# Codebook lookup, then three normalised attention layers over a batch of images

A Trainium2 kernel in Tile, and a series of changes to it. Each change is traced through the code, then its result is given.

Each image is handled by the generators stats0, stage1, rows2, stage2 and stage3, which issue instructions up to a yield. A heap always advances the generator with the smallest time, and each yielded weight moves that time on by length * step / total, so these numbers set the code order in which the images interleave. stage1 normalises a chunk, scores it against the codebook on TensorE, picks the nearest code on VectorE, adds its row by an indirect DMA, and applies block-local attention; stage2 is a softmax gate over all tokens and stage3 a linear attention with a layer norm. Chunks pass between stages through DRAM tiles, while SBUF and PSUM tiles share a few slots per tag. A tile keeps its slot until its last access, and tracked dependencies in code order become the semaphore waits.

## The inputs

The reference program's inputs, by name, type and shape:

~~~text
x: float32 [16, 64, 64, 256]
L0_conv_embeddings: float32 [256, 1024]
L1_conv_Wf: float32 [256, 32]
L1_conv_bf: float32 [32]
L1_conv_Wg: float32 [256, 32]
L1_conv_bg: float32 [32]
L1_conv_Wh: float32 [256, 256]
L1_conv_bh: float32 [256]
L2_conv_w1: float32 [256]
L2_conv_b1: float32 [1]
L2_conv_w2: float32 [256]
L2_conv_b2: float32 [1]
L2_conv_w3: float32 [256]
L2_conv_b3: float32 [1]
L3_conv_w_qkv: float32 [256, 384]
L3_conv_w_out: float32 [128, 256]
L3_conv_b_out: float32 [256]
L3_conv_gamma: float32 [256]
L3_conv_beta: float32 [256]
~~~

## The kernel

This version passes the check below.

~~~python
import heapq
from contextlib import ExitStack
import concourse.bass as bass
import concourse.tile as tile
from concourse import bass_isa, mybir
from concourse._compat import with_exitstack
from concourse.masks import make_identity
F32 = mybir.dt.float32
BF16 = mybir.dt.bfloat16
U32 = mybir.dt.uint32
AF = mybir.ActivationFunctionType
ALU = mybir.AluOpType
AX = mybir.AxisListType
P = 128
C = 256
NK = C // P
TOK = 4096
NT = TOK // P
CH = 4
NCHUNK = NT // CH
CW = CH * P
G = 32
GC = C // G
ROW = 64
CODES = 1024
CK = 32
HEADS = 4
DH = 32
URGENT = 3000
LAGR = 0.03
LAG2 = 0.2
LAG3 = 0.68
@with_exitstack
def kernel_body(
    ctx: ExitStack,
    tc: tile.TileContext,
    x, xT, emb, emb_rows, wf, bf, wg, bg, wh, bh,
    w1, b1, w2, b2, w3, b3,
    w_qkv, w_out, b_out, gamma, beta,
    out,
):
    nc = tc.nc
    nb = x.shape[0]
    ctx.enter_context(nc.allow_non_contiguous_dma(reason="small weight vectors"))
    const = ctx.enter_context(tc.tile_pool(name="const", bufs=1))
    xa = ctx.enter_context(tc.tile_pool(name="xa", bufs=8))
    xb = ctx.enter_context(tc.tile_pool(name="xb", bufs=5))
    s1p = ctx.enter_context(tc.tile_pool(name="s1p", bufs=2))
    s2p = ctx.enter_context(tc.tile_pool(name="s2p", bufs=1))
    s3p = ctx.enter_context(tc.tile_pool(name="s3p", bufs=2))
    wts = ctx.enter_context(tc.tile_pool(name="wts", bufs=1))
    small = ctx.enter_context(tc.tile_pool(name="small", bufs=2))
    dram = ctx.enter_context(tc.tile_pool(name="dram", bufs=2, space=bass.MemoryType.DRAM))
    ps_m = ctx.enter_context(tc.tile_pool(name="ps_m", bufs=4, space=bass.MemoryType.PSUM))
    ps_w = ctx.enter_context(tc.tile_pool(name="ps_w", bufs=2, space=bass.MemoryType.PSUM))
    def bank(name):
        return ps_m.tile([P, 512], F32, tag="pm", name=name)
    def wide(name):
        return ps_w.tile([P, 1024], F32, tag="pw", name=name)
    ident = const.tile([P, P], F32, name="ident")
    make_identity(nc, ident)
    def blocks(name, size, value):
        t = const.tile([P, P], F32, name=name)
        nc.gpsimd.memset(t, value)
        v = t.rearrange("p (g c) -> p g c", c=size)
        n = P // size
        nc.gpsimd.affine_select(
            out=v, in_=v, compare_op=ALU.is_ge, fill=0.0, base=0,
            pattern=[[-size, n], [0, size]], channel_multiplier=1,
        )
        nc.gpsimd.affine_select(
            out=v, in_=v, compare_op=ALU.is_ge, fill=0.0, base=size - 1,
            pattern=[[size, n], [0, size]], channel_multiplier=-1,
        )
        return t
    gmat = blocks("gmat", GC, 1.0 / GC)
    ngmat = const.tile([P, P], F32, name="ngmat")
    nc.vector.tensor_scalar(ngmat, gmat, -1.0, None, ALU.mult)
    dmat = const.tile([P, P], F32, name="dmat")
    nc.vector.tensor_tensor(dmat, ident, gmat, ALU.subtract)
    hmask = blocks("hmask", DH, 1.0)
    neg_mat = s1p.tile([P, P], F32, tag="t4", name="neg_mat", bufs=5)
    nc.vector.memset(neg_mat, -1.0)
    neg32 = const.tile([P, 32], F32, name="neg32")
    nc.vector.memset(neg32, -1.0)
    half = const.tile([P, 1], F32, name="half")
    nc.vector.memset(half, 0.5)
    mhalf = const.tile([P, 4], F32, name="mhalf")
    nc.vector.memset(mhalf, -0.5)
    eps5 = const.tile([P, 1], F32, name="eps5")
    nc.vector.memset(eps5, 1e-5)
    PARTS = 3
    ones3 = const.tile([P, P], BF16, name="ones3")
    nc.gpsimd.memset(ones3, 0.0)
    nc.gpsimd.memset(ones3[0:PARTS, :], 1.0)
    below = const.tile([P, PARTS - 1], F32, name="below")
    nc.gpsimd.memset(below, 1.0)
    nc.gpsimd.affine_select(
        out=below, in_=below, compare_op=ALU.is_ge, fill=0.0, base=-1,
        pattern=[[-1, PARTS - 1]], channel_multiplier=1,
    )
    def row_tile(name):
        t = const.tile([P, 2, C], BF16, name=name)
        nc.gpsimd.memset(t, 0.0)
        return t
    h_row, qv_row, x_row = row_tile("h_row"), row_tile("qv_row"), row_tile("x_row")
    def put_row(dst, v, weight, tag, plus=None):
        v3 = small.tile([P, NK, PARTS], F32, tag="v3", name=f"v3_{tag}")
        nc.scalar.copy(v3, v.unsqueeze(2).to_broadcast([P, NK, PARTS]))
        pb = bank(f"prow_{tag}")
        weight(pb[:PARTS, :C], v3, plus)
        row = small.tile([PARTS, C], F32, tag="prow", name=f"row_{tag}", bufs=1)
        nc.scalar.copy(row, pb[:PARTS, :C])
        for n in range(PARTS - 1):
            top = small.tile([PARTS, C], BF16, tag="ptop", name=f"top_{tag}_{n}", bufs=1)
            nc.gpsimd.tensor_copy(top, row)
            off = small.tile([PARTS, C], F32, tag="poff", name=f"off_{tag}_{n}", bufs=1)
            nc.gpsimd.tensor_tensor(off, top, below[0:PARTS, n : n + 1].to_broadcast([PARTS, C]), ALU.mult)
            nc.gpsimd.tensor_tensor(row, row, off, ALU.subtract)
        nc.gpsimd.tensor_copy(dst[0:PARTS, :, :], row.unsqueeze(1).to_broadcast([PARTS, 2, C]))
    def by_weight(w):
        def make(out, v3, plus):
            for k in range(NK):
                nc.tensor.matmul(
                    out, lhsT=v3[:, k, :], rhs=w[:, k, :], start=(k == 0), stop=(plus is None and k == NK - 1),
                    skip_group_check=True,
                )
            for k in range(NK if plus is not None else 0):
                nc.tensor.matmul(
                    out[:, k * P : (k + 1) * P], lhsT=plus[:, k, :], rhs=ident, start=False, stop=(k == NK - 1),
                    skip_group_check=True,
                )
        return make
    def by_identity(out, v3, plus):
        for k in range(NK):
            nc.tensor.matmul(out[:, k * P : (k + 1) * P], lhsT=v3[:, k, :], rhs=ident, start=True, stop=True)
    e_raw = s2p.tile([P, NK, CODES], F32, tag="x0b", name="e_raw", bufs=2)
    nc.sync.dma_start(out=e_raw, in_=emb.rearrange("(k p) n -> p k n", p=P))
    e2 = const.tile([P, NK, CODES], F32, name="e2")
    nc.scalar.mul(e2, e_raw, 2.0)
    e_sq = s2p.tile([P, NK, CODES], F32, tag="x2b", name="e_sq", bufs=2)
    nc.vector.tensor_tensor(e_sq, e_raw, e_raw, ALU.mult)
    ne2 = const.tile([P, CODES], F32, name="ne2")
    for hf in range(2):
        pe = bank(f"pe_{hf}")
        for k in range(NK):
            nc.tensor.matmul(
                pe, lhsT=neg_mat, rhs=e_sq[:, k, hf * 512 : (hf + 1) * 512],
                start=(k == 0), stop=(k == NK - 1),
            )
        nc.scalar.copy(ne2[:, hf * 512 : (hf + 1) * 512], pe)
    def load_wfg(t):
        nc.sync.dma_start(out=t[:, :, 0:CK], in_=wf.rearrange("(k p) n -> p k n", p=P))
        nc.sync.dma_start(out=t[:, :, CK : 2 * CK], in_=wg.rearrange("(k p) n -> p k n", p=P))
    w_src = w_qkv.rearrange("(k p) (s n) -> p k s n", p=P, s=3)
    gam = s3p.tile([P, C], F32, tag="v2", name="gam", bufs=5)
    nc.scalar.dma_start(out=gam, in_=gamma.rearrange("(o n) -> o n", o=1).to_broadcast([P, C]))
    def centred(src, name):
        t = const.tile([P, 2, C], F32, name=name)
        nc.scalar.dma_start(out=t[:, 0, :], in_=src)
        m = small.tile([P, 1], F32, tag="cen", name=f"cen_{name}")
        nc.vector.tensor_reduce(m, t[:, 0, :], AX.X, ALU.add)
        nc.vector.tensor_scalar(m, m, -1.0 / C, None, ALU.mult)
        nc.vector.tensor_scalar(t[:, 0, :], t[:, 0, :], m, None, ALU.add)
        nc.vector.tensor_tensor(t[:, 1, :], t[:, 0, :], gam, ALU.mult)
        return t
    wo2 = centred(w_out, "wo2")
    bo2 = centred(b_out.rearrange("(o n) -> o n", o=1).to_broadcast([P, C]), "bo2")
    nc.vector.tensor_scalar(bo2, bo2, float(DH ** 0.5 / HEADS), None, ALU.mult)
    bfg = const.tile([P, 1], F32, name="bfg")
    for n, v in enumerate((bf, bf, bg, bg)):
        nc.scalar.dma_start(out=bfg[n * CK : (n + 1) * CK, :], in_=v.rearrange("(n o) -> n o", o=1))
    bh3 = const.tile([P, NK, PARTS], F32, name="bh3")
    for n in range(PARTS):
        nc.scalar.dma_start(out=bh3[:, :, n], in_=bh.rearrange("(k p) -> p k", p=P))
    one = const.tile([P, 1], F32, name="one")
    nc.vector.memset(one, 1.0)
    bet = const.tile([P, NK], F32, name="bet")
    nc.scalar.dma_start(out=bet, in_=beta.rearrange("(k p) -> p k", p=P))
    wrow_raw = const.tile([P, NK, 4], F32, name="wrow_raw")
    for n, w in enumerate((w1, w2, w3)):
        nc.scalar.dma_start(out=wrow_raw[:, :, n : n + 1], in_=w.rearrange("(k p o) -> p k o", p=P, o=1))
    wrow_n = const.tile([P, NK, P], F32, name="wrow_n")
    nc.vector.memset(wrow_n, 0.0)
    brow = const.tile([P, 1], F32, name="brow")
    nc.vector.memset(brow, 0.0)
    for n, bias in enumerate((b1, b2, b3)):
        for j in range(4):
            col = 32 * j + n
            nc.scalar.dma_start(out=brow[col : col + 1, :], in_=bias.rearrange("(n o) -> n o", o=1))
    attn = []
    for n in range(2):
        t = const.tile([P, CH, P], F32, name=f"attn_{n}")
        nc.vector.memset(t, 0.0)
        attn.append(t)
    m8s = []
    for n in range(4):
        t = const.tile([P, 8], F32, name=f"m8_{n}")
        nc.vector.memset(t, 3.0e38)
        m8s.append(t)
    def stats_tile(name):
        return small.tile([P, NK, NCHUNK, 6], F32, tag="gn_st", name=name, bufs=3)
    def chunk_stats(st, xt, ch):
        for k in range(NK):
            nc.vector.bn_stats(st[:, k, ch, :], xt[:, k, :])
    def gn_finish(st, kind, b):
        tag = f"{kind}_{b}"
        mv = small.tile([P, NK, 2], F32, tag="gn_mv", name=f"mv_{tag}")
        for k in range(NK):
            nc.vector.bn_aggr(mv[:, k, :], st[:, k, :, :].rearrange("p c s -> p (c s)"))
        mean = mv[:, :, 0]
        pg = bank(f"pg_{tag}")
        nc.tensor.matmul(pg[:, 0:NK], lhsT=dmat, rhs=mean, start=True, stop=True)
        nc.tensor.matmul(pg[:, NK : 2 * NK], lhsT=ngmat, rhs=mean, start=True, stop=True)
        d2 = small.tile([P, NK], F32, tag="gn_d", name=f"d_{tag}")
        nc.scalar.activation(d2, pg[:, 0:NK], AF.Square)
        pv = bank(f"pv_{tag}")
        nc.tensor.matmul(pv[:, 0:NK], lhsT=gmat, rhs=mv[:, :, 1], start=True, stop=False)
        nc.tensor.matmul(pv[:, 0:NK], lhsT=gmat, rhs=d2, start=False, stop=True)
        scale = small.tile([P, NK], F32, tag=f"gn_s{kind}", name=f"s_{tag}", bufs=3)
        nc.scalar.activation(scale, pv[:, 0:NK], AF.Identity, bias=eps5)
        nmean = small.tile([P, NK], F32, tag=f"gn_nm{kind}", name=f"nm_{tag}", bufs=3)
        nc.scalar.copy(nmean, pg[:, NK : 2 * NK])
        nc.gpsimd.tensor_tensor(scale, scale, mhalf[:, 0:NK], ALU.pow)
        nbias = small.tile([P, NK], F32, tag=f"gn_nb{kind}", name=f"nb_{tag}", bufs=3)
        nc.gpsimd.tensor_tensor(nbias, nmean, scale, ALU.mult)
        return scale, nmean, nbias
    def scaled(t, scale, engine):
        for k in range(NK):
            v = t[:, k]
            if engine is nc.scalar:
                nc.scalar.activation(v, v, AF.Copy, scale=scale[:, k : k + 1])
            else:
                engine.tensor_scalar(v, v, scale[:, k : k + 1], None, ALU.mult)
    norm0 = {}
    def stats0(b):
        tag = f"s0_{b}"
        st = stats_tile(f"st_{tag}")
        src = xT[b].rearrange("(k p) n -> p k n", p=P)
        for ch in range(NCHUNK):
            xt = xb.tile([P, NK, CW], F32, tag="xb", name=f"xs_{tag}_{ch}")
            nc.sync.dma_start(out=xt, in_=src[:, :, ch * CW : (ch + 1) * CW])
            chunk_stats(st, xt, ch)
            yield 1.5
        with tc.high_priority(offset=URGENT):
            norm0[b] = gn_finish(st, "n0", b)
        yield 2
    x2_d, norm2 = {}, {}
    def stage1(b):
        tag = f"s1_{b}"
        scale, _, nbias = norm0.pop(b)
        src = xT[b].rearrange("(k p) n -> p k n", p=P)
        tok = x[b].rearrange("(t p) c -> p t c", p=P)
        xt, xc, xn, nx2, pxt = {}, {}, {}, {}, {}
        def load(ch):
            xt[ch] = xa.tile([P, NK, CW], F32, tag="xa", name=f"xt_{tag}_{ch}")
            nc.sync.dma_start(out=xt[ch], in_=src[:, :, ch * CW : (ch + 1) * CW])
        def tokens(ch):
            xc[ch] = s1p.tile([P, CH, C], F32, tag="xc", name=f"xc_{tag}_{ch}")
            nc.sync.dma_start(out=xc[ch], in_=tok[:, ch * CH : (ch + 1) * CH, :])
        def norm(ch):
            xn[ch] = s1p.tile([P, NK, CW], F32, tag="xn", name=f"xn_{tag}_{ch}")
            sq = s1p.tile([P, NK, CW], F32, tag="t4", name=f"sq_{tag}_{ch}", bufs=5)
            for k in range(NK):
                nc.scalar.activation(
                    xn[ch][:, k, :], xt[ch][:, k, :], AF.Identity, bias=nbias[:, k : k + 1], scale=scale[:, k : k + 1]
                )
                nc.scalar.activation(
                    sq[:, k, :], xt[ch][:, k, :], AF.Square, bias=nbias[:, k : k + 1], scale=scale[:, k : k + 1]
                )
            px = bank(f"px_{tag}_{ch}")
            for t in range(CH):
                for k in range(NK):
                    nc.tensor.matmul(
                        px[32 * t : 32 * t + 32, :P], lhsT=neg32, rhs=sq[:, k, t * P : (t + 1) * P],
                        start=(k == 0), stop=(k == NK - 1),
                    )
            xrow = small.tile([P, P], F32, tag="xrow", name=f"xrow_{tag}_{ch}", bufs=1)
            nc.scalar.copy(xrow, px[:, :P])
            pxt[ch] = bank(f"pxt_{tag}_{ch}")
            nc.tensor.transpose(pxt[ch][:, :P], xrow, ident)
        def norm_rows(ch):
            px = pxt.pop(ch)
            nx2[ch] = small.tile([P, CH], F32, tag="x2", name=f"nx2_{tag}_{ch}")
            nc.vector.tensor_copy(nx2[ch], px[:, :P].rearrange("p (t n) -> p t n", n=32)[:, :, 0])
        st1 = stats_tile(f"st1_{tag}")
        def back(ch):
            for k in range(NK):
                pt = bank(f"pt_{tag}_{ch}_{k}")
                for t in range(CH):
                    nc.tensor.transpose(
                        pt[:, t * P : (t + 1) * P], xc[ch][:, t, k * P : (k + 1) * P], ident
                    )
                nc.scalar.copy(xt[ch][:, k, :], pt)
            chunk_stats(st1, xt[ch], ch)
        load(0)
        load(1)
        norm(0)
        norm_rows(0)
        tokens(0)
        wfg_n = wts.tile([P, NK, 2 * CK], F32, tag="wfg_n", name=f"wfg_{tag}")
        load_wfg(wfg_n)
        wh_n = wts.tile([P, NK, C], F32, tag="wh_n", name=f"wh_{tag}")
        nc.sync.dma_start(out=wh_n, in_=wh.rearrange("(k p) n -> p k n", p=P))
        yield 4
        for ch in range(NCHUNK):
            for t in range(CH):
                T = ch * CH + t
                nn = s1p.tile([P, CODES], F32, tag="t4", name=f"nn_{tag}_{T}", bufs=5)
                nc.scalar.activation(nn, ne2, AF.Identity, bias=nx2[ch][:, t : t + 1])
                pd = wide(f"pd_{tag}_{T}")
                for hf in range(2):
                    cols = slice(hf * 512, (hf + 1) * 512)
                    for k in range(NK):
                        nc.tensor.matmul(
                            pd[:, cols], lhsT=xn[ch][:, k, t * P : (t + 1) * P], rhs=e2[:, k, cols],
                            start=(k == 0), stop=(k == NK - 1),
                        )
                nd = s1p.tile([P, CODES], F32, tag="t4", name=f"nd_{tag}_{T}", bufs=5)
                m8 = m8s[T % 4]
                nc.vector.tensor_tensor_reduce(
                    out=nd, in0=pd, in1=nn, scale=1.0, scalar=-3.0e38, op0=ALU.add, op1=ALU.max,
                    accum_out=m8[:, 0:1],
                )
                i8 = small.tile([P, 8], U32, tag="i8", name=f"i8_{tag}_{T}", bufs=4)
                nc.vector.max_index(i8, m8, nd)
                nc.gpsimd.indirect_dma_start(
                    out=xc[ch][:, t, :], out_offset=None,
                    in_=emb_rows, in_offset=bass.IndirectOffsetOnAxis(ap=i8[:, 0:1], axis=0),
                    compute_op=ALU.add,
                )
                yield 4
                if t == 1:
                    if ch + 2 < NCHUNK:
                        load(ch + 2)
                    if ch + 1 < NCHUNK:
                        norm(ch + 1)
                        yield 2
                if t == 2:
                    if ch + 1 < NCHUNK:
                        norm_rows(ch + 1)
                    if ch > 0:
                        back(ch - 1)
                        yield 2
                    if ch + 1 < NCHUNK:
                        tokens(ch + 1)
        back(NCHUNK - 1)
        yield 3
        with tc.high_priority(offset=URGENT):
            scale, nmean, _ = gn_finish(st1, "n1", b)
            scaled(wfg_n, scale, nc.scalar)
            scaled(wh_n, scale, nc.vector)
            pb = bank(f"pb_{tag}")
            for n in range(4):
                for k in range(NK):
                    nc.tensor.matmul(
                        pb[n * CK : (n + 1) * CK, 0:1], lhsT=wfg_n[:, k, (n // 2) * CK : (n // 2 + 1) * CK],
                        rhs=nmean[:, k : k + 1], start=(k == 0), stop=(k == NK - 1),
                    )
            bfg_n = small.tile([P, 1], F32, tag="bfg_n", name=f"bfg_{tag}")
            nc.scalar.activation(bfg_n, pb[:, 0:1], AF.Identity, bias=bfg)
            put_row(h_row, nmean, by_weight(wh_n), f"h_{tag}", plus=bh3)
        yield 5
        hs = {}
        st2 = stats_tile(f"st2_{tag}")
        def attend(ch):
            X = xt[ch]
            pfg = bank(f"pfg_{tag}_{ch}")
            HW = CW // 2
            for k in range(NK):
                for n in range(4):
                    nc.tensor.matmul(
                        pfg[n * CK : (n + 1) * CK, :HW], lhsT=wfg_n[:, k, (n // 2) * CK : (n // 2 + 1) * CK],
                        rhs=X[:, k, (n % 2) * HW : (n % 2 + 1) * HW], start=(k == 0), stop=(k == NK - 1),
                    )
            fg = s1p.tile([2 * CK, 2, HW], F32, tag="t4", name=f"fg_{tag}_{ch}", bufs=5)
            for n in range(2):
                part = slice(2 * n * CK, 2 * (n + 1) * CK)
                nc.scalar.activation(fg[:, n, :], pfg[part, :HW], AF.Identity, bias=bfg_n[part, :])
            ph = wide(f"ph_{tag}_{ch}").rearrange("p (t c) -> p t c", c=C)
            for t in range(CH):
                for k in range(NK):
                    nc.tensor.matmul(
                        ph[:, t, :], lhsT=X[:, k, t * P : (t + 1) * P], rhs=wh_n[:, k, :],
                        start=(t % 2 == 0 and k == 0), stop=False, skip_group_check=True,
                    )
                if t % 2 == 1:
                    nc.tensor.matmul(
                        ph[:, t - 1 : t + 1, :], lhsT=ones3, rhs=h_row, start=False, stop=True, skip_group_check=True
                    )
            hs[ch] = s1p.tile([P, CH, C], F32, tag="xn", name=f"h_{tag}_{ch}")
            nc.scalar.copy(hs[ch], ph)
            at = attn[ch % 2]
            for n in range(2):
                psc = bank(f"psc_{tag}_{ch}_{n}").rearrange("p (t i) -> p t i", i=P)
                part = slice(n * CK, (n + 1) * CK)
                for t in range(2):
                    cols = slice(t * P, (t + 1) * P)
                    nc.tensor.matmul(psc[:, t, :], lhsT=fg[part, 1, cols], rhs=fg[part, 0, cols], start=True, stop=True)
                for r in range(2):
                    rows = slice(r * ROW, (r + 1) * ROW)
                    nc.scalar.activation(at[rows, 2 * n : 2 * n + 2, rows], psc[rows, 0:2, rows], AF.Tanh, scale=0.5)
            for r in range(2):
                rows = slice(r * ROW, (r + 1) * ROW)
                nc.scalar.activation(at[rows, :, rows], at[rows, :, rows], AF.Identity, scale=0.5, bias=half[rows, :])
        x2_d[b] = []
        def mix(ch):
            at = attn[ch % 2]
            po = wide(f"po_{tag}_{ch}").rearrange("p (k n) -> p k n", k=NK)
            for t in range(CH):
                for k in range(NK):
                    nc.tensor.matmul(
                        po[:, k, t * P : (t + 1) * P], lhsT=hs[ch][:, t, k * P : (k + 1) * P], rhs=at[:, t, :],
                        start=True, stop=True,
                    )
            nc.vector.tensor_tensor(xt[ch], po, xt[ch], ALU.add)
            chunk_stats(st2, xt[ch], ch)
            d = dram.tile([P, NK, CW], F32, tag=f"x2_{ch}", name=f"x2_{tag}_{ch}", bufs=4)
            nc.sync.dma_start(out=d, in_=xt[ch])
            x2_d[b].append(d)
        attend(0)
        yield 6
        for ch in range(NCHUNK):
            if ch + 1 < NCHUNK:
                attend(ch + 1)
                yield 6
            mix(ch)
            yield 4
        with tc.high_priority(offset=URGENT):
            norm2[b] = gn_finish(st2, "n2", b)
        yield 2
    gates_d, rows_d = {}, {}
    def rows2(b):
        tag = f"r2_{b}"
        scale, nmean, _ = norm2[b]
        with tc.high_priority(offset=URGENT):
            pb = bank(f"pbr_{tag}")
            for k in range(NK):
                nc.scalar.activation(
                    wrow_n[:, k, :].rearrange("p (j n) -> p j n", n=32)[:, :, 0:3],
                    wrow_raw[:, k : k + 1, 0:3].to_broadcast([P, 4, 3]), AF.Copy, scale=scale[:, k : k + 1],
                )
            for k in range(NK):
                nc.tensor.matmul(
                    pb[:, 0:1], lhsT=wrow_n[:, k, :], rhs=nmean[:, k : k + 1], start=(k == 0), stop=(k == NK - 1)
                )
            brow_n = small.tile([P, 1], F32, tag="brow_n", name=f"brow_{tag}")
            nc.scalar.activation(brow_n, pb[:, 0:1], AF.Identity, bias=brow)
        x01 = small.tile([P, NT, 2], F32, tag="x01", name=f"x01_{tag}", bufs=3)
        rd = dram.tile([3, 2, 4, CW], F32, tag="rows", name=f"rows_{tag}", bufs=3)
        for h in range(2):
            pr = bank(f"pr_{tag}_{h}")
            for j in range(4):
                xt = xb.tile([P, NK, CW], F32, tag="xb", name=f"xr_{tag}_{h}_{j}")
                nc.sync.dma_start(out=xt, in_=x2_d[b][4 * h + j])
                part = slice(32 * j, 32 * j + 32)
                for k in range(NK):
                    nc.tensor.matmul(
                        pr[part, :], lhsT=wrow_n[:, k, part], rhs=xt[:, k, :], start=(k == 0), stop=(k == NK - 1)
                    )
            rows = s1p.tile([P, CW], F32, tag="t4", name=f"rows_{tag}_{h}", bufs=5)
            nc.scalar.activation(rows, pr, AF.Identity, bias=brow_n)
            for n in range(3):
                for j in range(4):
                    nc.sync.dma_start(out=rd[n : n + 1, h, j, :], in_=rows[32 * j + n : 32 * j + n + 1, :])
            pt = bank(f"prt_{tag}_{h}")
            for t in range(CH):
                nc.tensor.transpose(pt[:, t * P : (t + 1) * P], rows[:, t * P : (t + 1) * P], ident)
            nc.vector.tensor_copy(
                x01[:, 16 * h : 16 * h + 16, :].rearrange("p (j t) n -> p j t n", t=CH),
                pt.rearrange("p (t j n) -> p j t n", j=4, n=32)[:, :, :, 0:2],
            )
            yield 4
        rows_d[b] = x01, rd
    def stage2(b):
        tag = f"s2_{b}"
        HT = TOK // 2
        x01, rd = rows_d.pop(b)
        ext = small.tile([P, 2], F32, tag="ext", name=f"ext_{tag}", bufs=1)
        nc.vector.tensor_reduce(ext[:, 0:1], x01[:, :, 0], AX.X, ALU.max)
        nc.vector.tensor_reduce(ext[:, 1:2], x01[:, :, 0], AX.X, ALU.min, negate=True)
        ab = small.tile([P, 2], F32, tag="ab", name=f"ab_{tag}", bufs=1)
        nc.gpsimd.partition_all_reduce(ab, ext, P, bass_isa.ReduceOp.max)
        nmax = small.tile([P, NT], F32, tag="nmax", name=f"nmax_{tag}", bufs=1)
        nc.vector.tensor_scalar(nmax, x01[:, :, 1], ab[:, 0:1], -1.0, ALU.mult, ALU.mult)
        nc.vector.scalar_tensor_tensor(nmax, x01[:, :, 1], ab[:, 1:2], nmax, op0=ALU.mult, op1=ALU.min)
        den = small.tile([P, 2, NT], F32, tag="den", name=f"den_{tag}", bufs=1)
        num = small.tile([P, 2, NT], F32, tag="num", name=f"num_{tag}", bufs=1)
        halves = []
        for h in range(2):
            x0b = s2p.tile([P, HT], F32, tag="x0b", name=f"x0b_{tag}_{h}", bufs=2)
            x2b = s2p.tile([P, HT], F32, tag="x2b", name=f"x2b_{tag}_{h}", bufs=2)
            for dst, n in ((x0b, 0), (x2b, 2)):
                nc.sync.dma_start(
                    out=dst, in_=rd[n : n + 1, h, :, :].rearrange("o j n -> o (j n)").to_broadcast([P, HT])
                )
            halves.append((x0b, x2b))
        yield 2
        for h, (x0b, x2b) in enumerate(halves):
            for T in range(NT):
                ex = s2p.tile([P, HT], F32, tag="ex", name=f"ex_{tag}_{h}_{T}", bufs=2)
                nc.scalar.activation(
                    ex, x0b, AF.Exp, bias=nmax[:, T : T + 1], scale=x01[:, T, 1:2], accum_out=den[:, h, T : T + 1]
                )
                nc.vector.tensor_tensor_reduce(
                    out=ex, in0=ex, in1=x2b, scale=1.0, scalar=0.0, op0=ALU.mult, op1=ALU.add,
                    accum_out=num[:, h, T : T + 1],
                )
                yield 2.4
        gate = small.tile([P, NT], F32, tag="gate", name=f"gate_{tag}", bufs=1)
        nc.vector.tensor_tensor(gate, den[:, 0, :], den[:, 1, :], ALU.add)
        nc.vector.reciprocal(gate, gate)
        nsum = small.tile([P, NT], F32, tag="nsum", name=f"nsum_{tag}", bufs=1)
        nc.vector.tensor_tensor(nsum, num[:, 0, :], num[:, 1, :], ALU.add)
        nc.vector.tensor_tensor(gate, gate, nsum, ALU.mult)
        nc.scalar.activation(gate, gate, AF.Exp, scale=-1.0)
        nc.vector.tensor_scalar(gate, gate, 1.0, None, ALU.add)
        nc.vector.reciprocal(gate, gate)
        pg = bank(f"pgt_{tag}")
        nc.tensor.transpose(pg[:NT, :P], gate, ident)
        grow = small.tile([NT, P], F32, tag="grow", name=f"grow_{tag}")
        nc.vector.tensor_copy(grow, pg[:NT, :P])
        gd = dram.tile([NT, P], F32, tag="gate", name=f"gd_{tag}")
        nc.sync.dma_start(out=gd, in_=grow)
        gates_d[b] = gd
        yield 4
    def stage3(b):
        tag = f"s3_{b}"
        dst = out[b].rearrange("(t p) c -> p t c", p=P)
        scale, nmean, _ = norm2.pop(b)
        gd, x2 = gates_d.pop(b), x2_d.pop(b)
        st3 = stats_tile(f"st3_{tag}")
        x3 = []
        wk_n = wts.tile([P, NK, P], F32, tag="wk_n", name=f"wk_{tag}")
        nc.sync.dma_start(out=wk_n, in_=w_src[:, :, 1, :])
        wqv_n = wts.tile([P, NK, 2 * P], F32, tag="wqv_n", name=f"wqv_{tag}")
        nc.sync.dma_start(out=wqv_n[:, :, 0:P], in_=w_src[:, :, 0, :])
        nc.sync.dma_start(out=wqv_n[:, :, P:], in_=w_src[:, :, 2, :])
        xm = small.tile([P, NK], F32, tag="xm", name=f"xm_{tag}")
        nc.gpsimd.tensor_tensor(xm, bet, nmean, ALU.subtract)
        put_row(x_row, xm, by_identity, f"x_{tag}")
        for ch in range(NCHUNK):
            xt = xb.tile([P, NK, CW], F32, tag="xb", name=f"xg_{tag}_{ch}")
            nc.sync.dma_start(out=xt, in_=x2[ch])
            gb = s3p.tile([P, CW], F32, tag="gb", name=f"gb_{tag}_{ch}")
            nc.sync.dma_start(
                out=gb,
                in_=gd[ch * CH : (ch + 1) * CH, :].rearrange("t p -> (t p)").rearrange("(o n) -> o n", o=1)
                .to_broadcast([P, CW]),
            )
            u = s3p.tile([P, NK, CW], F32, tag="u4", name=f"u_{tag}_{ch}")
            for k in range(NK):
                nc.scalar.activation(u[:, k, :], gb, AF.Identity, bias=one, scale=scale[:, k : k + 1])
                nc.vector.scalar_tensor_tensor(
                    xt[:, k, :], xt[:, k, :], nmean[:, k : k + 1], u[:, k, :], op0=ALU.add, op1=ALU.mult
                )
            chunk_stats(st3, xt, ch)
            d = dram.tile([P, NK, CW], F32, tag=f"x3_{ch}", name=f"x3_{tag}_{ch}")
            nc.sync.dma_start(out=d, in_=xt)
            x3.append(d)
            yield 4
        with tc.high_priority(offset=URGENT):
            scale, nmean, _ = gn_finish(st3, "n3", b)
            scaled(wk_n, scale, nc.scalar)
            scaled(wqv_n, scale, nc.vector)
            put_row(qv_row, nmean, by_weight(wqv_n), f"qv_{tag}")
        yield 4
        nkm = small.tile([P, NCHUNK], F32, tag="nkm", name=f"nkm_{tag}")
        ks = small.tile([P, NCHUNK], F32, tag="ks", name=f"ks_{tag}")
        al = small.tile([P, NCHUNK], F32, tag="al", name=f"al_{tag}")
        ksum = small.tile([P, 1], F32, tag="ksum", name=f"ksum_{tag}")
        ctxa = wts.tile([P, P], F32, tag="ctxa", name=f"ctx_{tag}")
        qvs, qTs = {}, []
        def queries(ch):
            qv = qvs.pop(ch)
            pq = bank(f"pq_{tag}_{ch}")
            for t in range(CH):
                nc.tensor.transpose(pq[:, t * P : (t + 1) * P], qv[:, t, 0, :], ident)
            qT = s3p.tile([P, CW], F32, tag="v2", name=f"qT_{tag}_{ch}", bufs=5)
            nc.scalar.activation(qT, pq, AF.Copy, scale=float(DH ** -0.5))
            qd_ = dram.tile([P, CW], F32, tag=f"qT_{ch}", name=f"qd_{tag}_{ch}")
            nc.sync.dma_start(out=qd_, in_=qT)
            qTs.append(qd_)
        for ch in range(NCHUNK):
            xt = xb.tile([P, NK, CW], F32, tag="xb", name=f"xk_{tag}_{ch}")
            nc.sync.dma_start(out=xt, in_=x3[ch])
            pk = bank(f"pk_{tag}_{ch}")
            for k in range(NK):
                nc.tensor.matmul(pk, lhsT=wk_n[:, k, :], rhs=xt[:, k, :], start=(k == 0), stop=(k == NK - 1))
            now = nkm[:, ch : ch + 1]
            nc.vector.tensor_reduce(now, pk, AX.X, ALU.max, negate=True)
            if ch > 0:
                last = nkm[:, ch - 1 : ch]
                nc.gpsimd.tensor_scalar(now, now, last, None, ALU.min)
                nc.scalar.activation(al[:, ch : ch + 1], last, AF.Exp, scale=-1.0, bias=now)
            kx = s3p.tile([P, CW], F32, tag="v2", name=f"kx_{tag}_{ch}", bufs=5)
            nc.scalar.activation(kx, pk, AF.Exp, bias=now, accum_out=ks[:, ch : ch + 1])
            if ch > 0:
                nc.gpsimd.tensor_tensor(ksum, ksum, al[:, ch : ch + 1], ALU.mult)
                nc.gpsimd.tensor_tensor(ksum, ksum, ks[:, ch : ch + 1], ALU.add)
            else:
                nc.gpsimd.tensor_copy(ksum, ks[:, 0:1])
            qv = s3p.tile([P, CH, 2, P], F32, tag="u4", name=f"qv_{tag}_{ch}")
            qvs[ch] = qv
            for pr in range(CH // 2):
                pqv = bank(f"pqv_{tag}_{ch}_{pr}").rearrange("p (j n) -> p j n", j=2)
                for j in range(2):
                    t = 2 * pr + j
                    for k in range(NK):
                        nc.tensor.matmul(
                            pqv[:, j, :], lhsT=xt[:, k, t * P : (t + 1) * P], rhs=wqv_n[:, k, :],
                            start=(j == 0 and k == 0), stop=False, skip_group_check=True,
                        )
                nc.tensor.matmul(pqv, lhsT=ones3, rhs=qv_row, start=False, stop=True, skip_group_check=True)
                nc.scalar.copy(qv[:, 2 * pr : 2 * pr + 2, :, :].rearrange("p j s n -> p j (s n)"), pqv)
            pkt = bank(f"pkt_{tag}_{ch}")
            for t in range(CH):
                nc.tensor.transpose(pkt[:, t * P : (t + 1) * P], kx[:, t * P : (t + 1) * P], ident)
            ek = s3p.tile([P, CH, P], F32, tag="v2", name=f"ek_{tag}_{ch}", bufs=5)
            nc.scalar.copy(ek.rearrange("p t d -> p (t d)"), pkt)
            yield 5
            if ch > 0:
                queries(ch - 1)
            q4 = qv[:, :, 0, :].rearrange("p t (h d) -> p t h d", d=DH)
            qm = small.tile([P, CH, HEADS], F32, tag="qm", name=f"qm_{tag}_{ch}")
            nc.vector.tensor_reduce(qm, q4, AX.X, ALU.max)
            nc.gpsimd.tensor_tensor(q4, q4, qm.unsqueeze(3).to_broadcast([P, CH, HEADS, DH]), ALU.subtract)
            nc.scalar.activation(qv[:, :, 0, :], qv[:, :, 0, :], AF.Exp)
            qd = small.tile([P, CH, HEADS], F32, tag="qd", name=f"qd_{tag}_{ch}")
            nc.vector.tensor_reduce(qd, q4, AX.X, ALU.add)
            nc.vector.reciprocal(qd, qd)
            nc.gpsimd.tensor_tensor(q4, q4, qd.unsqueeze(3).to_broadcast([P, CH, HEADS, DH]), ALU.mult)
            pc = bank(f"pc_{tag}_{ch}")
            for t in range(CH):
                nc.tensor.matmul(pc[:, :P], lhsT=ek[:, t, :], rhs=qv[:, t, 1, :], start=(t == 0), stop=(t == CH - 1))
            if ch > 0:
                nc.vector.scalar_tensor_tensor(
                    ctxa, ctxa, al[:, ch : ch + 1], pc[:, :P], op0=ALU.mult, op1=ALU.add
                )
            else:
                nc.vector.tensor_copy(ctxa, pc[:, :P])
            yield 5
        queries(NCHUNK - 1)
        rk = small.tile([P, 1], F32, tag="rk", name=f"rk_{tag}")
        nc.vector.reciprocal(rk, ksum)
        with tc.high_priority(offset=URGENT):
            pt = bank(f"pct_{tag}")
            nc.tensor.transpose(pt[:, :P], ctxa, ident)
            ctx_bd = wts.tile([P, P], F32, tag="ctx_bd", name=f"ctxbd_{tag}")
            nc.vector.tensor_tensor(ctx_bd, pt[:, :P], hmask, ALU.mult)
            pw = bank(f"pw_{tag}")
            nc.tensor.matmul(pw, lhsT=ctx_bd, rhs=wo2, start=True, stop=True)
            wctx = wts.tile([P, 2, C], F32, tag="wctx", name=f"wctx_{tag}")
            nc.vector.scalar_tensor_tensor(
                wctx, pw.rearrange("p (s c) -> p s c", s=2), rk, bo2, op0=ALU.mult, op1=ALU.add
            )
        yield 4
        for ch in range(NCHUNK):
            xt = xb.tile([P, NK, CW], F32, tag="xb", name=f"xo_{tag}_{ch}")
            nc.sync.dma_start(out=xt, in_=x3[ch])
            qT = s3p.tile([P, CW], F32, tag="qo", name=f"qo_{tag}_{ch}")
            nc.sync.dma_start(out=qT, in_=qTs[ch])
            y = s3p.tile([P, CH, C], F32, tag="u4", name=f"y_{tag}_{ch}")
            for pr in range(2):
                ss = small.tile([P, 2], F32, tag="ln_ss", name=f"lss_{tag}_{ch}_{pr}")
                pos = []
                for j in range(2):
                    t = 2 * pr + j
                    po = bank(f"po_{tag}_{ch}_{t}").rearrange("p (s c) -> p s c", s=2)
                    nc.tensor.matmul(po, lhsT=qT[:, t * P : (t + 1) * P], rhs=wctx, start=True, stop=True)
                    nc.scalar.activation(po[:, 0, :], po[:, 0, :], AF.Square, accum_out=ss[:, j : j + 1])
                    pos.append(po)
                rs = small.tile([P, 2], F32, tag="ln_rs", name=f"lrs_{tag}_{ch}_{pr}")
                nc.gpsimd.tensor_scalar(rs, ss, 1.0 / C, 1e-3, ALU.mult, ALU.add)
                nc.gpsimd.tensor_tensor(rs, rs, mhalf[:, 0:2], ALU.pow)
                px = bank(f"pxo_{tag}_{ch}_{pr}").rearrange("p (j c) -> p j c", c=C)
                for j in range(2):
                    t = 2 * pr + j
                    for k in range(NK):
                        nc.tensor.matmul(
                            px[:, j, k * P : (k + 1) * P], lhsT=xt[:, k, t * P : (t + 1) * P], rhs=ident,
                            is_transpose=True, start=(j == 0 and k == 0), stop=False, skip_group_check=True,
                        )
                nc.tensor.matmul(px, lhsT=ones3, rhs=x_row, start=False, stop=True, skip_group_check=True)
                xs = s3p.tile([P, 2, C], F32, tag="v2", name=f"xs_{tag}_{ch}_{pr}", bufs=5)
                nc.scalar.copy(xs, px)
                for j in range(2):
                    t = 2 * pr + j
                    nc.vector.scalar_tensor_tensor(
                        y[:, t, :], pos[j][:, 1, :], rs[:, j : j + 1], xs[:, j, :], op0=ALU.mult, op1=ALU.add
                    )
                yield 3
            nc.sync.dma_start(out=dst[:, ch * CH : (ch + 1) * CH, :], in_=y)
    tasks = []
    for b in range(nb):
        if b > 0:
            tasks.append((b - 0.6, 0.3, stats0(b), 14))
        tasks.append((b, 1.0, stage1(b), 263))
        tasks.append((b + 1 + LAGR, 0.1, rows2(b), 8))
        tasks.append((b + 1 + LAG2, 1.0, stage2(b), 160))
        tasks.append((b + 2 + LAG3, 1.0, stage3(b), 170))
    for _ in stats0(0):
        pass
    queue = [(start, n) for n, (start, _, _, _) in enumerate(tasks)]
    heapq.heapify(queue)
    while queue:
        now, n = heapq.heappop(queue)
        _, length, gen, total = tasks[n]
        step = next(gen, None)
        if step is not None:
            heapq.heappush(queue, (now + length * step / total, n))
def kernel(
    x, L0_conv_embeddings, L1_conv_Wf, L1_conv_bf, L1_conv_Wg, L1_conv_bg, L1_conv_Wh, L1_conv_bh,
    L2_conv_w1, L2_conv_b1, L2_conv_w2, L2_conv_b2, L2_conv_w3, L2_conv_b3,
    L3_conv_w_qkv, L3_conv_w_out, L3_conv_b_out, L3_conv_gamma, L3_conv_beta,
):
    import numpy as np
    import concourse.bacc as bacc
    from concourse.bass_utils import run_bass_kernel_spmd
    x = np.asarray(x)
    emb = np.asarray(L0_conv_embeddings)
    given = [
        ("x", x.reshape(x.shape[0], TOK, C)),
        ("xT", x.reshape(x.shape[0], TOK, C).transpose(0, 2, 1)),
        ("emb", emb),
        ("emb_rows", emb.T),
        ("wf", L1_conv_Wf), ("bf", L1_conv_bf), ("wg", L1_conv_Wg), ("bg", L1_conv_bg),
        ("wh", L1_conv_Wh), ("bh", L1_conv_bh),
        ("w1", L2_conv_w1), ("b1", L2_conv_b1), ("w2", L2_conv_w2), ("b2", L2_conv_b2),
        ("w3", L2_conv_w3), ("b3", L2_conv_b3),
        ("w_qkv", L3_conv_w_qkv), ("w_out", L3_conv_w_out), ("b_out", L3_conv_b_out),
        ("gamma", L3_conv_gamma), ("beta", L3_conv_beta),
    ]
    nc = bacc.Bacc("TRN2", target_bir_lowering=False, num_devices=1)
    arrays, args = {}, []
    for name, a in given:
        a = np.ascontiguousarray(a)
        arrays[f"in_{name}"] = a
        args.append(nc.dram_tensor(f"in_{name}", a.shape, mybir.dt.from_np(a.dtype), kind="ExternalInput").ap())
    o = nc.dram_tensor("out_0", (x.shape[0], TOK, C), F32, kind="ExternalOutput").ap()
    with tile.TileContext(nc) as tc:
        kernel_body(tc, *args, o)
    r = run_bass_kernel_spmd(nc, [arrays], core_ids=[0])
    return r.results[0]["out_0"].reshape(x.shape)
~~~

## The check

Each version is built for the chip and then run in the instruction-level simulator with its race detector on. The run must end, and the outputs must be finite and agree with the reference within bounds. A version can fail by a data race (a PSUM bank conflict among them), a semaphore race, a deadlock, NaN or inf, wrong values, a read of memory that it has not written, or a refusal by the build. The simulator fills memory that was never written with NaN and refuses most reads of bytes that still belong to an earlier tile. Tile gives a tile its slot at its first write; tiles of one tag take their slots in the order in which the code first writes them, while other ready work may be reordered; a deadlock over slots is found when the kernel is built.

## Change 1, to the kernel above

~~~diff
--- before.py
+++ after.py
@@ -27,9 +27,10 @@
 HEADS = 4
 DH = 32
 URGENT = 3000
+LAG1, LEN1 = 0.06, 0.6
 LAGR = 0.03
-LAG2 = 0.2
-LAG3 = 0.68
+LAG2 = 0.17
+LAG3 = 0.06
 @with_exitstack
 def kernel_body(
     ctx: ExitStack,
@@ -43,7 +44,8 @@
     nb = x.shape[0]
     ctx.enter_context(nc.allow_non_contiguous_dma(reason="small weight vectors"))
     const = ctx.enter_context(tc.tile_pool(name="const", bufs=1))
-    xa = ctx.enter_context(tc.tile_pool(name="xa", bufs=8))
+    xa = ctx.enter_context(tc.tile_pool(name="xa", bufs=3))
+    xm = ctx.enter_context(tc.tile_pool(name="xm", bufs=3))
     xb = ctx.enter_context(tc.tile_pool(name="xb", bufs=5))
     s1p = ctx.enter_context(tc.tile_pool(name="s1p", bufs=2))
     s2p = ctx.enter_context(tc.tile_pool(name="s2p", bufs=1))
@@ -245,7 +247,7 @@
         with tc.high_priority(offset=URGENT):
             norm0[b] = gn_finish(st, "n0", b)
         yield 2
-    x2_d, norm2 = {}, {}
+    x1_d, norm1 = {}, {}
     def stage1(b):
         tag = f"s1_{b}"
         scale, _, nbias = norm0.pop(b)
@@ -284,6 +286,7 @@
             nx2[ch] = small.tile([P, CH], F32, tag="x2", name=f"nx2_{tag}_{ch}")
             nc.vector.tensor_copy(nx2[ch], px[:, :P].rearrange("p (t n) -> p t n", n=32)[:, :, 0])
         st1 = stats_tile(f"st1_{tag}")
+        x1_d[b] = []
         def back(ch):
             for k in range(NK):
                 pt = bank(f"pt_{tag}_{ch}_{k}")
@@ -293,15 +296,14 @@
                     )
                 nc.scalar.copy(xt[ch][:, k, :], pt)
             chunk_stats(st1, xt[ch], ch)
+            d = dram.tile([P, NK, CW], F32, tag=f"x1_{ch}", name=f"x1_{tag}_{ch}")
+            nc.sync.dma_start(out=d, in_=xt.pop(ch))
+            x1_d[b].append(d)
         load(0)
         load(1)
         norm(0)
         norm_rows(0)
         tokens(0)
-        wfg_n = wts.tile([P, NK, 2 * CK], F32, tag="wfg_n", name=f"wfg_{tag}")
-        load_wfg(wfg_n)
-        wh_n = wts.tile([P, NK, C], F32, tag="wh_n", name=f"wh_{tag}")
-        nc.sync.dma_start(out=wh_n, in_=wh.rearrange("(k p) n -> p k n", p=P))
         yield 4
         for ch in range(NCHUNK):
             for t in range(CH):
@@ -331,8 +333,6 @@
                 )
                 yield 4
                 if t == 1:
-                    if ch + 2 < NCHUNK:
-                        load(ch + 2)
                     if ch + 1 < NCHUNK:
                         norm(ch + 1)
                         yield 2
@@ -344,10 +344,28 @@
                         yield 2
                     if ch + 1 < NCHUNK:
                         tokens(ch + 1)
+                    if ch + 2 < NCHUNK:
+                        load(ch + 2)
         back(NCHUNK - 1)
+        with tc.high_priority(offset=URGENT):
+            norm1[b] = gn_finish(st1, "n1", b)
         yield 3
+    x2_d, norm2 = {}, {}
+    def layer1(b):
+        tag = f"l1_{b}"
+        scale, nmean, _ = norm1.pop(b)
+        x1 = x1_d.pop(b)
+        wfg_n = wts.tile([P, NK, 2 * CK], F32, tag="wfg_n", name=f"wfg_{tag}")
+        load_wfg(wfg_n)
+        wh_n = wts.tile([P, NK, C], F32, tag="wh_n", name=f"wh_{tag}")
+        nc.sync.dma_start(out=wh_n, in_=wh.rearrange("(k p) n -> p k n", p=P))
+        xt = {}
+        def load(ch):
+            xt[ch] = xm.tile([P, NK, CW], F32, tag="xm", name=f"xt_{tag}_{ch}")
+            nc.sync.dma_start(out=xt[ch], in_=x1[ch])
+        load(0)
+        load(1)
         with tc.high_priority(offset=URGENT):
-            scale, nmean, _ = gn_finish(st1, "n1", b)
             scaled(wfg_n, scale, nc.scalar)
             scaled(wh_n, scale, nc.vector)
             pb = bank(f"pb_{tag}")
@@ -388,7 +406,7 @@
                     nc.tensor.matmul(
                         ph[:, t - 1 : t + 1, :], lhsT=ones3, rhs=h_row, start=False, stop=True, skip_group_check=True
                     )
-            hs[ch] = s1p.tile([P, CH, C], F32, tag="xn", name=f"h_{tag}_{ch}")
+            hs[ch] = s1p.tile([P, CH, C], F32, tag="h", name=f"h_{tag}_{ch}")
             nc.scalar.copy(hs[ch], ph)
             at = attn[ch % 2]
             for n in range(2):
@@ -418,6 +436,8 @@
             d = dram.tile([P, NK, CW], F32, tag=f"x2_{ch}", name=f"x2_{tag}_{ch}", bufs=4)
             nc.sync.dma_start(out=d, in_=xt[ch])
             x2_d[b].append(d)
+            if ch + 2 < NCHUNK:
+                load(ch + 2)
         attend(0)
         yield 6
         for ch in range(NCHUNK):
@@ -693,12 +713,17 @@
             nc.sync.dma_start(out=dst[:, ch * CH : (ch + 1) * CH, :], in_=y)
     tasks = []
     for b in range(nb):
+        last = b == nb - 1
         if b > 0:
-            tasks.append((b - 0.6, 0.3, stats0(b), 14))
-        tasks.append((b, 1.0, stage1(b), 263))
-        tasks.append((b + 1 + LAGR, 0.1, rows2(b), 8))
-        tasks.append((b + 1 + LAG2, 1.0, stage2(b), 160))
-        tasks.append((b + 2 + LAG3, 1.0, stage3(b), 170))
+            tasks.append((b - 0.7, 0.5, stats0(b), 14))
+        tasks.append((b, 1.0, stage1(b), 160))
+        tasks.append((b + 1 + LAG1, 0.35 if last else LEN1, layer1(b), 90))
+        at = b + 1 + LAG1 + (0.35 if last else LEN1)
+        tasks.append((at + LAGR, 0.1, rows2(b), 8))
+        at = b + 1 + LAG1 + LEN1 + LAG2
+        tasks.append((at, 0.6 if last else 1.0, stage2(b), 160))
+        at += (0.6 if last else 1.0) + LAG3
+        tasks.append((at, 0.5 if last else 1.0, stage3(b), 170))
     for _ in stats0(0):
         pass
     queue = [(start, n) for n, (start, _, _, _) in enumerate(tasks)]
~~~

The change moves attention out of stage1 into a new layer1 generator, passes chunks through DRAM tiles x1_d, splits xa into two three-slot pools and retimes the tasks. Two things are to be checked: whether each image's stage3 makes its last reads of x_row, qv_row and the wts tiles before the next stage3 writes them, and whether three slots in xa and xm cover all chunks held by load.

stage3 of image nb - 2 ("old") starts at nb + 0.89 with length 1.0, that of image nb - 1 ("new") at nb + 1.49 with length 0.5. New weight w falls at old weight 102 + w/2. Old reads `rhs=x_row` from weight 120 to 165, after new's `put_row(x_row, ...)` at 102, so old would add a wrong row. Only a run shows that; slots stop the build first.

`back(ch - 1)` stands before `load(ch + 2)`, and mix(ch) stores chunk ch before loading ch + 2: three live chunks, three slots in xa and in xm.

Old writes y of chunk 2 at 132 and 135; new's chunk 3 (weight 66) also falls at 135. If new is popped first, its two pqv banks wait for qv of chunk 3. Both `u4` slots are held: by qv of chunk 2 until queries(2) at 137.5, and by y, which needs old's second pxo. Old's two po banks await that pxo, which finds all four `pm` banks held; queries(2) queues behind it. If old goes first, new's chunk 4 at 140 splits old's chunk 3 (138, 141) and closes the same circle.

Verdict: it deadlocks.

Result: the version deadlocked.

~~~text
DeadlockException: Deadlock detected!
Tile qv_s3_15_3_41583 (needed by I-41590, InstTensorCopy from kernel.py::635) is waiting for a slot of tag 'u4' of pool 's3p' (bufs=2); all of that tag's slots are held by qv_s3_15_2_41500, y_s3_14_2_41527.
Tile xk_s3_15_6_41854 (needed by I-41855, InstDMACopy from kernel.py::606) is waiting for a slot of tag 'xb' of pool 'xb' (bufs=5); all of that tag's slots are held by xk_s3_15_4_41674, xk_s3_15_5_41777, xo_s3_14_2_41523, xo_s3_14_3_41649, xo_s3_14_4_41752.
Tile pxo_s3_14_2_1_41615 (needed by I-41616, InstMatmult from kernel.py::700) is waiting for a slot of tag 'pm' of pool 'ps_m' (bufs=4); all of that tag's slots are held by po_s3_14_2_2_41606, po_s3_14_2_3_41609, pqv_s3_15_3_0_41584, pqv_s3_15_3_1_41591.
[cut]
~~~

## Change 2, to the kernel above

~~~diff
--- before.py
+++ after.py
@@ -27,9 +27,11 @@
 HEADS = 4
 DH = 32
 URGENT = 3000
+LAG1, LEN1 = 0.06, 0.7
 LAGR = 0.03
-LAG2 = 0.2
-LAG3 = 0.68
+LAG2 = 0.17
+LAG3, LENG = 0.06, 0.8
+LAG4 = 0.04
 @with_exitstack
 def kernel_body(
     ctx: ExitStack,
@@ -43,7 +45,8 @@
     nb = x.shape[0]
     ctx.enter_context(nc.allow_non_contiguous_dma(reason="small weight vectors"))
     const = ctx.enter_context(tc.tile_pool(name="const", bufs=1))
-    xa = ctx.enter_context(tc.tile_pool(name="xa", bufs=8))
+    xa = ctx.enter_context(tc.tile_pool(name="xa", bufs=3))
+    xm = ctx.enter_context(tc.tile_pool(name="xm", bufs=3))
     xb = ctx.enter_context(tc.tile_pool(name="xb", bufs=5))
     s1p = ctx.enter_context(tc.tile_pool(name="s1p", bufs=2))
     s2p = ctx.enter_context(tc.tile_pool(name="s2p", bufs=1))
@@ -245,7 +248,7 @@
         with tc.high_priority(offset=URGENT):
             norm0[b] = gn_finish(st, "n0", b)
         yield 2
-    x2_d, norm2 = {}, {}
+    x1_d, norm1 = {}, {}
     def stage1(b):
         tag = f"s1_{b}"
         scale, _, nbias = norm0.pop(b)
@@ -284,6 +287,7 @@
             nx2[ch] = small.tile([P, CH], F32, tag="x2", name=f"nx2_{tag}_{ch}")
             nc.vector.tensor_copy(nx2[ch], px[:, :P].rearrange("p (t n) -> p t n", n=32)[:, :, 0])
         st1 = stats_tile(f"st1_{tag}")
+        x1_d[b] = []
         def back(ch):
             for k in range(NK):
                 pt = bank(f"pt_{tag}_{ch}_{k}")
@@ -293,15 +297,14 @@
                     )
                 nc.scalar.copy(xt[ch][:, k, :], pt)
             chunk_stats(st1, xt[ch], ch)
+            d = dram.tile([P, NK, CW], F32, tag=f"x1_{ch}", name=f"x1_{tag}_{ch}")
+            nc.sync.dma_start(out=d, in_=xt.pop(ch))
+            x1_d[b].append(d)
         load(0)
         load(1)
         norm(0)
         norm_rows(0)
         tokens(0)
-        wfg_n = wts.tile([P, NK, 2 * CK], F32, tag="wfg_n", name=f"wfg_{tag}")
-        load_wfg(wfg_n)
-        wh_n = wts.tile([P, NK, C], F32, tag="wh_n", name=f"wh_{tag}")
-        nc.sync.dma_start(out=wh_n, in_=wh.rearrange("(k p) n -> p k n", p=P))
         yield 4
         for ch in range(NCHUNK):
             for t in range(CH):
@@ -331,8 +334,6 @@
                 )
                 yield 4
                 if t == 1:
-                    if ch + 2 < NCHUNK:
-                        load(ch + 2)
                     if ch + 1 < NCHUNK:
                         norm(ch + 1)
                         yield 2
@@ -344,10 +345,28 @@
                         yield 2
                     if ch + 1 < NCHUNK:
                         tokens(ch + 1)
+                    if ch + 2 < NCHUNK:
+                        load(ch + 2)
         back(NCHUNK - 1)
+        with tc.high_priority(offset=URGENT):
+            norm1[b] = gn_finish(st1, "n1", b)
         yield 3
+    x2_d, norm2 = {}, {}
+    def layer1(b):
+        tag = f"l1_{b}"
+        scale, nmean, _ = norm1.pop(b)
+        x1 = x1_d.pop(b)
+        wfg_n = wts.tile([P, NK, 2 * CK], F32, tag="wfg_n", name=f"wfg_{tag}")
+        load_wfg(wfg_n)
+        wh_n = wts.tile([P, NK, C], F32, tag="wh_n", name=f"wh_{tag}")
+        nc.sync.dma_start(out=wh_n, in_=wh.rearrange("(k p) n -> p k n", p=P))
+        xt = {}
+        def load(ch):
+            xt[ch] = xm.tile([P, NK, CW], F32, tag="xm", name=f"xt_{tag}_{ch}")
+            nc.sync.dma_start(out=xt[ch], in_=x1[ch])
+        load(0)
+        load(1)
         with tc.high_priority(offset=URGENT):
-            scale, nmean, _ = gn_finish(st1, "n1", b)
             scaled(wfg_n, scale, nc.scalar)
             scaled(wh_n, scale, nc.vector)
             pb = bank(f"pb_{tag}")
@@ -388,7 +407,7 @@
                     nc.tensor.matmul(
                         ph[:, t - 1 : t + 1, :], lhsT=ones3, rhs=h_row, start=False, stop=True, skip_group_check=True
                     )
-            hs[ch] = s1p.tile([P, CH, C], F32, tag="xn", name=f"h_{tag}_{ch}")
+            hs[ch] = s1p.tile([P, CH, C], F32, tag="h", name=f"h_{tag}_{ch}")
             nc.scalar.copy(hs[ch], ph)
             at = attn[ch % 2]
             for n in range(2):
@@ -418,6 +437,8 @@
             d = dram.tile([P, NK, CW], F32, tag=f"x2_{ch}", name=f"x2_{tag}_{ch}", bufs=4)
             nc.sync.dma_start(out=d, in_=xt[ch])
             x2_d[b].append(d)
+            if ch + 2 < NCHUNK:
+                load(ch + 2)
         attend(0)
         yield 6
         for ch in range(NCHUNK):
@@ -691,14 +712,21 @@
                     )
                 yield 3
             nc.sync.dma_start(out=dst[:, ch * CH : (ch + 1) * CH, :], in_=y)
-    tasks = []
+    tasks, free = [], {}
+    def task(stage, ready, length, gen, total):
+        start = max(ready, free.get(stage, 0.0))
+        free[stage] = start + length
+        tasks.append((start, length, gen, total))
+        return start + length
     for b in range(nb):
+        left = nb - 1 - b
         if b > 0:
-            tasks.append((b - 0.6, 0.3, stats0(b), 14))
-        tasks.append((b, 1.0, stage1(b), 263))
-        tasks.append((b + 1 + LAGR, 0.1, rows2(b), 8))
-        tasks.append((b + 1 + LAG2, 1.0, stage2(b), 160))
-        tasks.append((b + 2 + LAG3, 1.0, stage3(b), 170))
+            tasks.append((b - 0.7, 0.5, stats0(b), 14))
+        task("search", b, 1.0, stage1(b), 160)
+        end = task("layer1", b + 1 + LAG1, LEN1 if left else 0.35, layer1(b), 90)
+        task("rows", end + LAGR, 0.1, rows2(b), 8)
+        end = task("exps", end + LAG2, 1.0 if left else 0.6, stage2(b), 160)
+        task("layer3", end + LAG3, (0.5, 0.7)[left] if left < 2 else 1.0, stage3(b), 170)
     for _ in stats0(0):
         pass
     queue = [(start, n) for n, (start, _, _, _) in enumerate(tasks)]
~~~

The change moves attention from stage1 into a layer1 generator fed through x1_d, splits xa into two three-slot pools, and computes start times with a task helper. Two things are to be checked: whether the free times keep successive stage3 generators from interleaving on x_row, qv_row and the wts tiles, and whether back and mix release an xa or xm slot before load needs a fourth.

`start = max(ready, free.get(stage, 0.0))` puts stage3 of image b, the last apart, at b + 2.99; its length is 1.0, 0.7 for image nb - 2 and 0.5 for nb - 1. The last image is ready at nb + 1.59, but free["layer3"] is nb + 1.69, so it starts there. stage3 yields 32 + 4 + 80 + 4 + 48 = 168 of 170, so image nb - 2 issues its final code at nb + 0.99 + 0.7 × 168/170, about nb + 1.682. An earlier image, with length 1.0, issues its final code at about b + 3.978, before the next start at b + 3.99. Every read of `x_row`, `qv_row` and the stage3 wts tiles therefore stands in the code before the next stage3's first write; the tracked dependencies and slot releases then order them.

In stage1, load(0) and load(1) take two xa slots and load(2) the third. From ch = 1 on, `back(ch - 1)` stores and drops chunk ch - 1 before `load(ch + 2)`, leaving ch, ch + 1 and ch + 2. That store waits on transposes of xc, not on the new load. In layer1, mix(ch) ends with load(ch + 2) while only ch and ch + 1 are held, chunk ch - 1 having been stored by the previous mix. Neither pool needs a fourth slot.

Verdict: it passes the check.

Result: the version passed the check.

## Change 3, on top of change 2

~~~diff
--- before.py
+++ after.py
@@ -27,11 +27,10 @@
 HEADS = 4
 DH = 32
 URGENT = 3000
-LAG1, LEN1 = 0.06, 0.7
+LAG1, LEN1 = 0.06, 0.6
 LAGR = 0.03
 LAG2 = 0.17
-LAG3, LENG = 0.06, 0.8
-LAG4 = 0.04
+LAG3 = 0.06
 @with_exitstack
 def kernel_body(
     ctx: ExitStack,
~~~

The change shortens LEN1 from 0.7 to 0.6, which moves layer1's later steps and the tasks timed from its end, and deletes the constants LENG and LAG4. Two things are to be checked: whether nothing in the file still reads LENG or LAG4, and whether norm2[b], rows_d[b] and gates_d[b] are each filled before the retimed rows2, stage2 and stage3 take them.

The schedule lines read LAG1, LEN1, LAGR, LAG2 and LAG3: `b + 1 + LAG1, LEN1 if left else 0.35`, `end + LAGR`, `end + LAG2` and `end + LAG3`. LENG and LAG4 are named only in the two assignments that the diff removes, and LAG3 keeps its 0.06. No name is left undefined.

layer1 of image b starts at b + 1.06. Its yields reach 5 + 6 + 42 + 32 = 85 of 90 when `norm2[b] = gn_finish(st2, "n2", b)` runs, at about b + 1.627; rows2 first reads it at b + 1.69. rows2 sets `rows_d[b]` at weight 8 of 8, b + 1.79, and stage2 pops it at b + 1.83. stage2 sets `gates_d[b]` at 155.6/160, about b + 2.803, against stage3 at b + 2.89.

For the last image norm2 is set at b + 1.391 and read at b + 1.44; rows_d is set at b + 1.54, and free["exps"] holds stage2 to b + 1.83. gates_d is set at b + 2.414, and stage3 starts at b + 2.59, when image nb - 2 frees "layer3". Each entry is filled before it is taken.

Verdict: it passes the check.

Result: the version passed the check.

## Change 4, on top of change 3

~~~diff
--- before.py
+++ after.py
@@ -304,6 +304,10 @@
         norm(0)
         norm_rows(0)
         tokens(0)
+        wfg_n = wts.tile([P, NK, 2 * CK], F32, tag="wfg_n", name=f"wfg_{tag}")
+        load_wfg(wfg_n)
+        wh_n = wts.tile([P, NK, C], F32, tag="wh_n", name=f"wh_{tag}")
+        nc.sync.dma_start(out=wh_n, in_=wh.rearrange("(k p) n -> p k n", p=P))
         yield 4
         for ch in range(NCHUNK):
             for t in range(CH):
@@ -333,6 +337,8 @@
                 )
                 yield 4
                 if t == 1:
+                    if ch + 2 < NCHUNK:
+                        load(ch + 2)
                     if ch + 1 < NCHUNK:
                         norm(ch + 1)
                         yield 2
~~~

The change makes stage1 also load wfg_n and wh_n, and adds a load(ch + 2) at t == 1 while keeping the one at t == 2. Two things are to be checked: whether the xa slot that the added load needs can be freed by back(ch - 1) without waiting on that load, and whether stage1's wfg_n and wh_n share their single wts slots safely with layer1's tiles.

With xa at three slots, chunk ch = 1 reaches t == 1 holding chunks 0, 1 and 2, so the added load(3) has to wait for a slot. `back(0)` follows at t == 2: it transposes `xc`, copies into xt[0], takes statistics and stores the chunk to x1. It touches neither the waiting tile nor any result of it, and neither does norm(2), so that ready work is scheduled past the waiting load and chunk 0's slot is freed. The first load(3) takes it. The second call replaces xt[3] with a new tile; the first copy then has no accessor but its own DMA, so its slot passes on when that DMA ends. At ch = 0 the second load(2) follows the first through the third slot in the same manner.

stage1 of image b writes wfg_n and wh_n at time b, after layer1 of image b - 2 made its last reads, before b - 0.34. Only three DMAs access these tiles, and they wait on nothing but that release. layer1 of image b - 1, from b + 0.06, takes the slots after those DMAs and runs its own `load_wfg(wfg_n)` and `wh` load before `scaled`. It reads its own weights, and no circle forms.

Verdict: it passes the check.

Result: the version passed the check.
